# A change to a kernel

A Trainium2 kernel in raw Bass. Each change is traced through the code before it is run; then its result is given, and at the end why.

## The inputs

The reference program's inputs, by name, type and shape:

~~~text
x: float32 [2048, 64]
adj: int32 [2048, 2048]
L0_gnn_W: float32 [64, 64]
L0_gnn_a: float32 [128, 1]
L1_gnn_w_k: float32 [64, 8]
L1_gnn_w_q: float32 [64, 8]
L2_gnn_W: float32 [64, 64]
L2_gnn_a: float32 [128, 1]
L3_gnn_W: float32 [64, 64]
L3_gnn_a: float32 [128, 1]
~~~

## The kernel

This version passes the check below. Parts that the changes do not touch are left out, as marked.

~~~python
from contextlib import ExitStack
import concourse.bass as bass
from concourse import mybir
ALU = mybir.AluOpType
ACT = mybir.ActivationFunctionType
F32 = mybir.dt.float32
BF16 = mybir.dt.bfloat16
F16 = mybir.dt.float16
F8 = mybir.dt.float8e4
U8 = mybir.dt.uint8
AX_X = mybir.AxisListType.X
def graph_layers(nc, x_in, adj_in, weights_in, out, slopes):
    PART = 128
    F = 64
    N = x_in.shape[1] // F * PART
    NT = N // PART
    GT = 4
    NG = NT // GT
    GW = GT * PART
    FV = F + 1
    E = 8
    NL = 3
    LW = 2 * F + 2
    STACK = 9 * E
    STACKM = STACK + 3
    SCORE_SCALE = 1.0 / float(E) ** 0.5
    LN_EPS = 1e-5
    LENGTH_BOUND = float(F) ** 0.5 * 1.001
    HALF = F * 2
    VP = 2 * FV
    PART_SCALE = 2.0 ** 12
    LN_PART_SCALE = 12 * 0.6931471805599453
    HIDE = 2.0 ** 40
    with ExitStack() as ctx:
        def sb(name, shape, dt):
            return ctx.enter_context(nc.sbuf_tensor(name, shape, dt))
        def sem(name):
            return ctx.enter_context(nc.semaphore(name))
        adj = sb("adj", [PART, NG, NT, GW], U8)
# ... lines 40 to 48 left out
        ident = sb("ident", [PART, PART], F32)
        identb = sb("identb", [PART, PART], BF16)
        hide = sb("hide", [PART, PART], BF16)
        ones = sb("ones", [F, PART], F32)
        cst = sb("cst", [PART, 2], F32)
        powers = sb("powers", [PART, 2, GT], F32)
        xT = sb("xT", [PART, NG, GW], F32)
        sumsT = sb("sumsT", [FV, 2, GW], F32)
        r_row = sb("r_row", [PART, NG, GW], F32)
        stackT = r_row[:, :, :].rearrange("p g i -> p (g i)").bitcast(BF16).rearrange("p (w g i) -> p w g i", w=2, g=NG)
        kT, qT = stackT[0:STACKM, 0], stackT[0:STACKM, 1]
        prob16 = prob[:, :, :, :].bitcast(F16).rearrange("p g t (a i) -> p g t a i", a=2)
        val16 = val[:, :, :, :].bitcast(F16)
        hidden = adj[:, :, :, :].bitcast(F8)
        row_max = xT
        d_col = sb("d_col", [PART, NT], F32)
        b_col = sb("b_col", [PART, 2, NT], F32)
        dmax = sb("dmax", [PART, 1], F32)
        dmax1 = sb("dmax1", [1, 1], F32)
        shift = sb("shift", [PART, NL, 4], F32)
        w_norm = sb("w_norm", [PART, NL], F32)
# ... lines 70 to 80 left out
        mx = sb("mx", [PART, 3, NT], F32)
        psum = ctx.enter_context(nc.psum_tensor("psum", [PART, 8, 512], F32))
        TR, SRC, WH, MISC = 4, 5, 6, 7
        def acc(b):
            return psum[:, 2 + b % 2, 0:GT * FV].rearrange("p (t f) -> p t f", f=FV)
        def first_sums(q):
            return psum[:, q // 2, (q % 2) * VP:(q % 2) * VP + HALF + 1]
        def product_sums(k, q):
            return psum[:, k % 2, q * HALF:(q + 1) * HALF]
        def wh(b):
            return psum[:, b, 0:GT * (F + 2)].rearrange("p (t f) -> p t f", f=F + 2)
        def tiles(g):
            return slice(g * GT, (g + 1) * GT)
        SLOT = [0, 1, 0]
# ... lines 95 to 125 left out
        sums_done = sem("sums_done")
        sumsT_ready = sem("sumsT_ready")
# ... lines 128 to 138 left out
        x_ready = sem("x_ready")
        hn_ready = sem("hn_ready")
# ... lines 141 to 143 left out
        stackT_done = sem("stackT_done")
        stackT_ready = sem("stackT_ready")
        parts_step = sem("parts_step")
        hidden_ready = sem("hidden_ready")
        adj_back = sem("adj_back")
        max_scores = sem("max_scores")
        rowmax_ready = sem("rowmax_ready")
        rowmax_turned = sem("rowmax_turned")
        mx_ready = sem("mx_ready")
        m_step = sem("m_step")
        mT_done = sem("mT_done")
        mT_ready = sem("mT_ready")
        scores_done = sem("scores_done")
        exp_done = sem("exp_done")
        part_act = sem("part_act")
        part_dve = sem("part_dve")
        pa_ready = sem("pa_ready")
# ... lines 161 to 165 left out
        res_ready = sem("res_ready")
        def norm_at(layer, g):
            if layer == 0:
                return 2 * g
            if layer == "h":
                return 2 * g + 1
            return 2 * NG + (layer - 1) * NG + g
        def turn_at(al, g):
            return {0: 0, "h": 1, 1: 2, 2: 3}[al] * NG + g
        LAYER = [0, 2, 3]
        TERM = [1.0, 0.5, 0.0, 1.0 / 6.0]
        block = ctx.enter_context(nc.Block())
        @block.sync
        def _(sp):
            sp.dma_start(x[:, :, :], x_in.rearrange("p (t f) -> p t f", f=F)).then_inc(x_loaded, 16)
            sp.dma_start(wts[:, :], weights_in).then_inc(w_loaded, 16)
            for g in range(NG):
                sp.wait_ge(x_ready, 3 * NG + g + 1)
                sp.dma_start(out[:, g * GT * F:(g + 1) * GT * F],
                             x[:, tiles(g), :].rearrange("p t f -> p (t f)")).then_inc(stored, 16)
            sp.wait_ge(stored, 16 * NG)
        def norm_pool(pool, i, is_h):
            b = i % 2
            pool.wait_ge(mv_ready, i + 1)
            if is_h:
                pool.tensor_scalar(v[:, b, :], mv[:, b, :, 1], float(F), 1e-24, ALU.mult, ALU.max).then_inc(v_ready, 1)
            else:
                pool.tensor_scalar(v[:, b, :], mv[:, b, :, 1], LN_EPS, None, ALU.add).then_inc(v_ready, 1)
            pool.wait_ge(v_ready, i + 1)
            pool.tensor_tensor(rstd[:, b, :], v[:, b, :], powers[:, 0, :], ALU.pow).then_inc(rstd_ready, 1)
        @block.gpsimd
        def _(pool):
            pool.memset(ident[:, :], 0.0).then_inc(zeroed, 1)
            for g in range(NG):
                for c in range(4):
                    pool.dma_start(adj[:, g, 4 * c:4 * c + 4, :],
                                   adj_in[g, :, 4 * c * GW:(4 * c + 4) * GW].rearrange("p (t i) -> p t i", i=GW),
                                   max_dma_last_dim=8192).then_inc(adj_loaded[4 * g + c], 16)
                    if g == 0 and c == 0:
                        pool.wait_ge(zeroed, 1)
                        pool.affine_select(out=ident[:, :], in_=ident[:, :], compare_op=ALU.not_equal, fill=1.0,
                                           base=0, pattern=[[-1, PART]], channel_multiplier=1).then_inc(ident_ready, 1)
            pool.wait_ge(wnorm_ready, 1)
            pool.tensor_tensor(w_norm2[:, 1:NL], w_norm[:, 1:NL], powers[:, 1, 0:NL - 1], ALU.pow).then_inc(wnorm_ready, 1)
            pool.wait_ge(wnorm_ready, 2)
            pool.tensor_scalar(shift[:, 1:NL, 0], w_norm2[:, 1:NL], LENGTH_BOUND, 1e-6, ALU.mult, ALU.add).then_inc(bound_ready, 1)
            for g in range(NG):
                norm_pool(pool, norm_at(0, g), False)
                norm_pool(pool, norm_at("h", g), True)
            for layer in range(1, 4):
                for g in range(NG):
                    norm_pool(pool, norm_at(layer, g), False)
        def turned_act(act, n, g):
            act.wait_ge(tr_done, n + 1)
            act.activation(xT[0:F, g, :], psum[0:F, TR, :], ACT.Copy).then_inc(xT_ready, 1)
        def weights_act(act, al, g):
            k = al * NG + g
            act.wait_ge(shift_ready, 3 * (al + 1))
            act.wait_ge(d_ready, k + 1)
            act.activation(b_col[:, al % 2, tiles(g)], d_col[:, tiles(g)], ACT.Exp, bias=shift[:, al, 2:3],
                           scale=1.0 - slopes[al]).then_inc(b_ready, 1)
            act.activation(val[:, SLOT[al], tiles(g), F], d_col[:, tiles(g)], ACT.Exp, bias=shift[:, al, 3:4],
                           scale=slopes[al]).then_inc(weight_ready, 1)
        def row_act(act, al, g):
            k = al * NG + g
            act.wait_ge(src_done, k + 1)
            act.activation(r_row[:, g, :], psum[:, SRC, :], ACT.Relu, bias=shift[:, al, 1:2],
                           scale=1.0 - slopes[al]).then_inc(relu_ready, 1)
            act.wait_ge(relu_ready, k + 1)
            act.activation(r_row[:, g, :], r_row[:, g, :], ACT.Exp, scale=-1.0).then_inc(r_ready, 1)
        def elu_act(act, al, g):
            k = al * NG + g
            act.wait_ge(h_ready, k + 1)
            act.activation(e[:, k % 2], h[:, k % 2], ACT.Relu, scale=-1.0).then_inc(neg_ready, 1)
            act.wait_ge(neg_ready, k + 1)
            act.activation(e[:, k % 2], e[:, k % 2], ACT.Exp, scale=-1.0).then_inc(e_ready, 1)
        def next_inputs_act(act, al, g):
            turned_act(act, turn_at(al, g), g)
            weights_act(act, al, g)
            row_act(act, al, g)
        def hide_act(act, g):
            act.wait_ge(p_ready, (g + 1) * NT)
            for c in range(4):
                t = slice(4 * c, 4 * c + 4)
                act.activation(hidden[:, g, t, :], adj[:, g, t, :], ACT.Copy, bias=-1.0, saturate=False).then_inc(hidden_ready, 1)
        def show_act(act, g):
            for c in range(4):
                t = slice(4 * c, 4 * c + 4)
                act.activation(adj[:, g, t, :], hidden[:, g, t, :], ACT.Copy, bias=1.0).then_inc(adj_back, 1)
        def sums_act(act, k):
            act.wait_ge(sums_done, k + 1)
            if k > 1:
                act.wait_ge(acc_done, k - 1)
            act.activation(sumsT[:, k % 2, :], psum[0:FV, k % 2, :], ACT.Copy).then_inc(sumsT_ready, 1)
        def layer1_act(act):
            for g in range(NG):
                for which, dst in ((0, kT), (1, qT)):
                    act.wait_ge(stackT_done, 2 * g + which + 1)
                    act.activation(dst[0:STACKM, g, :], turned_stack(which), ACT.Copy).then_inc(stackT_ready, 1)
            for g in range(NG):
                act.wait_ge(mT_done, g + 1)
                act.activation(kT[0:STACKM, g, :], turned_stack(g % 2), ACT.Copy).then_inc(mT_ready, 1)
            for n in range(NG * NT // 2):
                act.wait_ge(scores_done, n + 1)
                act.activation(pair(n), pair(n), ACT.Exp, scale=SCORE_SCALE, bias=cst[:, 1:2]).then_inc(exp_done, 1)
                if part_by_act(n):
                    act.wait_ge(exp_done, n + 1)
                    act.activation(attention(n)[:, :, 0, :], pair(n), ACT.Copy).then_inc(part_act, 1)
            for g in range(NG):
                show_act(act, g)
            for g in range(NG):
                next_inputs_act(act, 1, g)
        def pair(n):
            return psum[:, 2 + 2 * (n % 3):4 + 2 * (n % 3), :]
        def attention(n):
            g, c = divmod(n, NT // 2)
            return prob16[:, g, 2 * c:2 * c + 2]
        def part_by_act(n):
            return n % 4 != 3
        def turned_stack(which):
            return psum[0:STACKM, [SRC, MISC][which], :].bitcast(BF16)[:, 0:GW]
        @block.scalar
        def _(act):
            act.wait_ge(consts_ready, 1)
            for g in range(NG):
                turned_act(act, turn_at(0, g), g)
            for g in range(NG):
                weights_act(act, 0, g)
            for g in range(NG):
                row_act(act, 0, g)
            for al in range(NL):
                for g in range(NG):
                    sums_act(act, al * NG + g)
                    elu_act(act, al, g)
                    if al == 0:
                        turned_act(act, turn_at("h", g), g)
                        hide_act(act, g)
                    if al == 1:
                        next_inputs_act(act, 2, g)
                if al == 0:
                    layer1_act(act)
        def block_dve(dve, al, g, jt):
            if jt == 0:
                dve.wait_ge(r_ready, al * NG + g + 1)
                if al > 0:
                    dve.wait_ge(adj_back, 4 * (g + 1))
                if al == 1:
                    dve.wait_ge(va_done, 3 * NG + g + 1)
                if al == 2:
                    dve.wait_ge(sums_done, NG + g + 1)
            if jt % GT == 0:
                dve.wait_ge(b_ready, al * NG + jt // GT + 1)
                if al == 0:
                    dve.wait_ge(adj_loaded[4 * g + jt // 4], 16)
            dve.scalar_tensor_tensor(out=prob[:, g, jt, :], in0=r_row[:, g, :], scalar=b_col[:, al % 2, jt:jt + 1],
                                     in1=adj[:, g, jt, :], op0=ALU.max, op1=ALU.mult).then_inc(p_ready, 1)
        def elu_dve(dve, al, g, step):
            k = al * NG + g
            b = k % 2
            a = acc(g)
            if step == 0:
                dve.wait_ge(acc_done, k + 1)
                dve.reciprocal(rinv[:, tiles(g)], a[:, :, F]).then_inc(rinv_ready, 1)
            if step == 1:
                dve.wait_ge(rinv_ready, k + 1)
                dve.tensor_tensor(h[:, b], a[:, :, 0:F], rinv[:, tiles(g)].unsqueeze(2).to_broadcast([PART, GT, F]),
                                  ALU.mult).then_inc(h_ready, 1)
            if step == 2:
                dve.wait_ge(h_ready, k + 1)
                dve.scalar_tensor_tensor(out=y[:, tiles(g), :], in0=h[:, b], scalar=0.0, in1=x[:, tiles(g), :],
                                         op0=ALU.max, op1=ALU.add).then_inc(y0_ready, 1)
            if step == 3:
                dve.wait_ge(e_ready, k + 1)
                dve.wait_ge(y0_ready, k + 1)
                dve.scalar_tensor_tensor(out=y[:, tiles(g), :], in0=e[:, b], scalar=-1.0, in1=y[:, tiles(g), :],
                                         op0=ALU.add, op1=ALU.add).then_inc(y_ready, 1)
        def norm_dve(dve, i, g, step, src, dst, given, count, done):
            b = i % 2
            if step == 0:
                dve.wait_ge(given, count)
                for q in range(GT):
                    last = dve.bn_stats(stats[:, b, q, :], src[:, g * GT + q, 0:F])
                last.then_inc(stats_ready, 1)
            if step == 1:
                dve.wait_ge(stats_ready, i + 1)
                for q in range(GT):
                    last = dve.bn_aggr(mv[:, b, q, :], stats[:, b, q, :])
                last.then_inc(mv_ready, 1)
            if step == 2:
                dve.wait_ge(mv_ready, i + 1)
                dve.wait_ge(rstd_ready, i + 1)
                for q in range(GT):
                    last = dve.tensor_scalar(dst[:, g * GT + q, :], src[:, g * GT + q, 0:F], mv[:, b, q, 0:1],
                                             rstd[:, b, q:q + 1], ALU.subtract, ALU.mult)
                last.then_inc(done, 1)
        def layer_norm_dve(dve, layer, g, step):
            norm_dve(dve, norm_at(layer, g), g, step, y, x, y_ready, layer * NG + g + 1, x_ready)
        def d_dve(dve, al, g):
            dve.wait_ge(wh_done, al * NG + g + 1)
            dve.tensor_copy(d_col[:, tiles(g)], wh(g if al == 0 else WH)[:, :, F + 1]).then_inc(d_ready, 1)
        def values_dve(dve, al, g):
            dve.wait_ge(weight_ready, al * NG + g + 1)
            v_g = val[:, SLOT[al], tiles(g), :]
            dve.tensor_tensor(v_g[:, :, 0:F], wh(g if al == 0 else WH)[:, :, 0:F],
                              v_g[:, :, F:F + 1].to_broadcast([PART, GT, F]), ALU.mult).then_inc(val_ready, 1)
        def split_rows_dve(dve, g):
            dve.wait_ge(hn_ready, g + 1)
            rows = y[:, tiles(g), :]
            v16 = val16[:, 1, tiles(g), :]
            dve.tensor_scalar(v16[:, :, 0:F], rows, PART_SCALE, None, ALU.mult).then_inc(parts_step, 1)
            dve.wait_ge(parts_step, 2 * g + 1)
            dve.scalar_tensor_tensor(out=v16[:, :, F:HALF], in0=rows, scalar=PART_SCALE, in1=v16[:, :, 0:F],
                                     op0=ALU.mult, op1=ALU.subtract).then_inc(parts_step, 1)
        def keys_dve(dve, g):
            src = psum[:, WH, 0:GT * 2 * E].rearrange("p (t f) -> p t f", f=2 * E)
            dve.wait_ge(kq_done, g + 1)
            n = 6 * g
            dve.tensor_copy(kq[:, 0], src).then_inc(kq_step, 1)
            for a in range(3):
                n += 1
                dve.wait_ge(kq_step, n)
                dve.tensor_copy(kq_part[:, a], kq[:, a]).then_inc(kq_step, 1)
                if a < 2:
                    n += 1
                    dve.wait_ge(kq_step, n)
                    dve.tensor_tensor(kq[:, a + 1], kq[:, a], kq_part[:, a], ALU.subtract).then_inc(kq_step, 1)
            dve.wait_ge(kq_step, n + 1)
            ks = k_stack[:, tiles(g), 0:STACK].rearrange("p t (a c e) -> p t a c e", a=3, c=3)
            qs = q_stack[:, tiles(g), 0:STACK].rearrange("p t (a c e) -> p t a c e", a=3, c=3)
            for a in range(3):
                dve.tensor_copy(ks[:, :, a, :, :], kq_part[:, a, :, 0:E].unsqueeze(2).to_broadcast([PART, GT, 3, E]))
                last = dve.tensor_copy(qs[:, :, :, a, :],
                                       kq_part[:, a, :, E:2 * E].unsqueeze(2).to_broadcast([PART, GT, 3, E]))
            last = dve.memset(q_stack[:, tiles(g), STACK:STACKM], 1.0)
            last.then_inc(stacks_ready, 1)
        def group_step_dve(dve, al, g, jt):
            if 2 <= jt < 6:
                elu_dve(dve, al, g, jt - 2)
            if jt in (6, 7, 10):
                layer_norm_dve(dve, LAYER[al], g, {6: 0, 7: 1, 10: 2}[jt])
            if al == 0 and jt in (11, 12, 14):
                norm_dve(dve, norm_at("h", g), g, {11: 0, 12: 1, 14: 2}[jt], x, y, x_ready, g + 1, hn_ready)
            if al == 0 and jt == 15:
                split_rows_dve(dve, g)
                keys_dve(dve, g)
            if al == 1 and jt == 11:
                d_dve(dve, 2, g)
            if al == 1 and jt == 12:
                values_dve(dve, 2, g)
        def product_dve(dve, n, g):
            k = n * NG + g
            b = k % 2
            rows = h[:, b]
            v16 = val16[:, n % 2, tiles(g), :]
            dve.wait_ge(va_done, k + 1)
            if n == 0:
                for c in range(2):
                    sums = psum[:, c, 0:2 * VP].rearrange("p (t f) -> p t f", f=VP)
                    dve.reciprocal(rinv[:, g * GT + 2 * c:g * GT + 2 * c + 2], sums[:, :, HALF])
                    last = dve.tensor_reduce(e[:, b, 2 * c:2 * c + 2, :], sums[:, :, 0:HALF].rearrange("p t (a f) -> p t f a", a=2),
                                             AX_X, ALU.add)
            else:
                last = dve.tensor_reduce(e[:, b], psum[:, b, :].rearrange("p (t a f) -> p t f a", t=GT, a=2), AX_X, ALU.add)
            last.then_inc(va_read, 1)
            dve.wait_ge(va_read, k + 1)
            dve.tensor_tensor(rows, e[:, b], rinv[:, tiles(g)].unsqueeze(2).to_broadcast([PART, GT, F]),
                              ALU.mult).then_inc(rows_ready, 1)
            dve.wait_ge(rows_ready, k + 1)
            if n < 3:
                dve.tensor_copy(v16[:, :, 0:F], rows).then_inc(va_part, 1)
                dve.wait_ge(va_part, k + 1)
                dve.tensor_tensor(v16[:, :, F:HALF], rows, v16[:, :, 0:F], ALU.subtract).then_inc(va_ready, 1)
            if n == 2:
                return
            before = x if n == 0 else y
            if n > 0:
                dve.wait_ge(res_ready, (NG if n == 3 else 0) + g + 1)
            dve.scalar_tensor_tensor(out=y[:, tiles(g), :], in0=rows, scalar=TERM[n] / PART_SCALE,
                                     in1=before[:, tiles(g), :], op0=ALU.mult,
                                     op1=ALU.add).then_inc(y_ready if n == 3 else res_ready, 1)
        def layer1_dve(dve):
            for n in range(NT * 2):
                jt, half = divmod(n, 2)
                scores = psum[:, 2 * (n % 4):2 * (n % 4) + 2, :]
                run = row_max[:, 2 * half:2 * half + 2, :]
                dve.wait_ge(max_scores, n + 1)
                if jt == 0:
                    dve.tensor_copy(run, scores).then_inc(rowmax_ready, 1)
                else:
                    dve.wait_ge(rowmax_ready, n - 1)
                    dve.tensor_tensor(run, scores, run, ALU.max).then_inc(rowmax_ready, 1)
            for g in range(NG):
                dve.wait_ge(rowmax_turned, g + 1)
                dve.tensor_reduce(mx[:, 0, tiles(g)], psum[:, g, :].rearrange("p (t j) -> p t j", j=PART), AX_X,
                                  ALU.max, negate=True).then_inc(mx_ready, 1)
            dve.wait_ge(mx_ready, NG)
            for a in range(3):
                if a:
                    dve.wait_ge(m_step, 2 * a)
                dve.tensor_copy(k_stack[:, :, STACK + a], mx[:, a, :]).then_inc(m_step, 1)
                if a < 2:
                    dve.wait_ge(m_step, 2 * a + 1)
                    dve.tensor_tensor(mx[:, a + 1, :], mx[:, a, :], k_stack[:, :, STACK + a],
                                      ALU.subtract).then_inc(m_step, 1)
            for n in range(NG * NT // 2):
                g, c = divmod(n, NT // 2)
                to = attention(n)
                if part_by_act(n):
                    dve.wait_ge(part_act, n + 1 - n // 4)
                else:
                    dve.wait_ge(exp_done, n + 1)
                    dve.tensor_copy(to[:, :, 0, :], pair(n)).then_inc(part_dve, 1)
                    dve.wait_ge(part_dve, n // 4 + 1)
                dve.tensor_tensor(to[:, :, 1, :], pair(n), to[:, :, 0, :], ALU.subtract).then_inc(pa_ready, 1)
                if g > 0 and c == 2:
                    product_dve(dve, 0, g - 1)
            product_dve(dve, 0, NG - 1)
            for n in range(1, 4):
                for g in range(NG):
                    product_dve(dve, n, g)
                    if n == 3:
                        for step in range(3):
                            layer_norm_dve(dve, 1, g, step)
                        d_dve(dve, 1, g)
                        values_dve(dve, 1, g)
        @block.vector
        def _(dve):
            dve.memset(ones[:, :], 1.0)
            dve.memset(cst[:, 0:1], 0.0)
            dve.memset(cst[:, 1:2], LN_PART_SCALE)
            dve.memset(powers[:, 0, :], -0.5)
            dve.memset(powers[:, 1, :], 0.5)
            dve.memset(val16[:, 1, :, HALF:HALF + 1], 1.0)
            dve.memset(k_stack[:, :, STACK:STACKM], 0.0).then_inc(consts_ready, 1)
            dve.wait_ge(w_loaded, 16)
            for al in range(NL):
                o = al * LW + 2 * F
                dve.tensor_copy(w_ext[:, al, 0:F], wts[:, al * LW:al * LW + F])
                dve.tensor_copy(a_rep[al][:, 0:PART], wts[:, o:o + 1].to_broadcast([F, PART]))
                last = dve.tensor_copy(a_rep[al][:, PART:PART + 2], wts[:, o:o + 2])
            last.then_inc(arep_ready, 1)
            dve.wait_ge(wa_done, 1)
            for al in range(NL):
                wa = psum[0:F, 5 + al, 0:PART + 2]
                dve.tensor_copy(w_src[:, al, :], wa[:, 0:PART])
                last = dve.tensor_copy(w_ext[:, al, F:F + 2], wa[:, PART:PART + 2])
            last.then_inc(wcopy_ready, 1)
            dve.wait_ge(wcopy_ready, 1)
            dve.tensor_tensor(w_dst2[:, :], w_ext[:, :, F + 1], w_ext[:, :, F + 1], ALU.mult).then_inc(wsq_ready, 1)
            dve.wait_ge(ident_ready, 1)
            dve.tensor_scalar(hide[:, :], ident[:, :], HIDE, None, ALU.mult)
            dve.tensor_copy(identb[:, :], ident[:, :]).then_inc(consts_ready, 1)
            dve.wait_ge(wnorm_done, 1)
            dve.tensor_copy(w_norm[:, 1:NL], psum[:, MISC, 256:256 + NL - 1]).then_inc(wnorm_ready, 1)
            for g in range(NG):
                d_dve(dve, 0, g)
            dve.wait_ge(d_ready, NG)
            dve.tensor_reduce(dmax[:, :], d_col[:, :], AX_X, ALU.max).then_inc(dmax_part, 1)
            dve.wait_ge(dmax_turned, 1)
            dve.tensor_reduce(dmax1[:, :], psum[0:1, MISC, 0:PART], AX_X, ALU.max).then_inc(dmax_one, 1)
            dve.wait_ge(dmax_spread, 1)
            dve.tensor_copy(shift[:, 0, 0:1], psum[:, MISC, 384:385]).then_inc(dmax_ready, 1)
            dve.wait_ge(dmax_ready, 1)
            for al in range(NL):
                if al == 1:
                    dve.wait_ge(bound_ready, 1)
                c = shift[:, al, 0:1]
                dve.tensor_scalar(shift[:, al, 1:2], c, 1.0 - slopes[al], None, ALU.mult).then_inc(shift_ready, 1)
                dve.tensor_scalar(shift[:, al, 2:3], c, slopes[al] - 1.0, None, ALU.mult).then_inc(shift_ready, 1)
                dve.tensor_scalar(shift[:, al, 3:4], c, -slopes[al], None, ALU.mult).then_inc(shift_ready, 1)
            for g in range(NG):
                values_dve(dve, 0, g)
            for al in range(NL):
                for g in range(NG):
                    for jt in range(NT):
                        block_dve(dve, al, g, jt)
                        if g > 0:
                            group_step_dve(dve, al, g - 1, jt)
                        elif al == 2:
                            group_step_dve(dve, 1, NG - 1, jt)
                if al != 1:
                    for jt in range(NT):
                        group_step_dve(dve, al, NG - 1, jt)
                if al == 0:
                    layer1_dve(dve)
        def turn_pe(pe, n, src, g, given, count):
            pe.wait_ge(given, count)
            if n > 0:
                pe.wait_ge(xT_ready, n)
            for q in range(GT):
                last = pe.transpose(psum[0:F, TR, q * PART:(q + 1) * PART], src[:, g * GT + q, 0:F], ident[:, :])
            last.then_inc(tr_done, 1)
        def wh_pe(pe, al, g):
            k = al * NG + g
            pe.wait_ge(xT_ready, turn_at(al, g) + 1)
            if al > 0 and g > 0:
                pe.wait_ge(val_ready, k)
# ... lines 563 to 566 left out
        def src_pe(pe, al, g):
            k = al * NG + g
            if k > 0:
                pe.wait_ge(relu_ready, k)
            pe.matmul(psum[:, SRC, :], w_src[:, al, :], xT[0:F, g, :], start=True, stop=True).then_inc(src_done, 1)
        def group_pe(pe, al, g):
            if al == 0:
                turn_pe(pe, turn_at("h", g), y, g, hn_ready, g + 1)
                pe.wait_ge(xT_ready, turn_at("h", g) + 1)
                if g > 0:
                    pe.wait_ge(stacks_ready, g)
                for q in range(GT):
                    last = pe.matmul(psum[:, WH, q * 2 * E:(q + 1) * 2 * E], xT[0:F, g, q * PART:(q + 1) * PART],
                                     wts[:, NL * LW:NL * LW + 2 * E], start=(q == 0), stop=(q == GT - 1),
                                     skip_group_check=True)
                last.then_inc(kq_done, 1)
            if al == 1:
                turn_pe(pe, turn_at(2, g), x, g, x_ready, 2 * NG + g + 1)
                wh_pe(pe, 2, g)
                src_pe(pe, 2, g)
        def turn_back_pe(pe, k):
            pe.wait_ge(sumsT_ready, k + 1)
            if k > 1:
                pe.wait_ge(h_ready, k - 1)
            for q in range(GT):
                last = pe.transpose(acc(k)[:, q, :], sumsT[:, k % 2, q * PART:(q + 1) * PART], ident[0:FV, 0:FV])
            last.then_inc(acc_done, 1)
        def group_sums_pe(pe, al, g):
            k = al * NG + g
            for jt in range(NT):
                pe.wait_ge(p_ready, k * NT + jt + 1)
                if jt % GT == 0:
                    pe.wait_ge(val_ready, al * NG + jt // GT + 1)
                if jt == 0 and al == 0:
                    pe.wait_ge(val_ready, NG)
                if jt == 0 and al == 1:
                    pe.wait_ge(va_read, 4 * NG)
                if jt == 0 and k > 1:
                    pe.wait_ge(sumsT_ready, k - 1)
                last = pe.matmul(psum[0:FV, k % 2, :], val[:, SLOT[al], jt, :], prob[:, g, jt, :],
                                 start=(jt == 0), stop=(jt == NT - 1))
                if jt == 1 and (g > 0 or al == 2):
                    turn_back_pe(pe, k - 1)
                if jt == (14 if al == 0 else 10):
                    if g > 0:
                        group_pe(pe, al, g - 1)
                    elif al == 2:
                        group_pe(pe, 1, NG - 1)
            last.then_inc(sums_done, 1)
            if g == NG - 1 and al != 1:
                turn_back_pe(pe, k)
        def turn_stack_pe(pe, which, g, stack):
            for q in range(GT):
                last = pe.transpose(turned_stack(which)[:, q * PART:(q + 1) * PART], stack[:, g * GT + q, :], identb[:, :])
            return last
        def layer1_pe(pe):
# ... lines 623 to 630 left out
            pe.wait_ge(stackT_ready, 2 * NG)
            pe.wait_ge(hidden_ready, 4 * NG)
            for n in range(NT * 2):
                jt, half = divmod(n, 2)
                if n == 0:
                    pe.wait_ge(h_ready, NG)
                if n > 3:
                    pe.wait_ge(rowmax_ready, n - 3)
                for a in range(2):
                    last = scores_pe(pe, psum[:, 2 * (n % 4) + a, :], jt, 2 * half + a, STACK)
                last.then_inc(max_scores, 1)
            pe.wait_ge(rowmax_ready, 2 * NT)
            for g in range(NG):
                for q in range(GT):
                    last = pe.transpose(psum[:, g, q * PART:(q + 1) * PART], row_max[:, g, q * PART:(q + 1) * PART],
                                        ident[:, :])
                last.then_inc(rowmax_turned, 1)
            for g in range(NG):
                pe.wait_ge(m_step, 5)
                if g > 1:
                    pe.wait_ge(mT_ready, g - 1)
                turn_stack_pe(pe, g % 2, g, k_stack).then_inc(mT_done, 1)
            pe.wait_ge(mT_ready, NG)
            pairs = NT // 2
            for n in range(NG * pairs + 2):
                if n < NG * pairs:
                    if n > 2:
                        pe.wait_ge(pa_ready, n - 2)
                    for a in range(2):
                        last = scores_pe(pe, psum[:, 2 + 2 * (n % 3) + a, :], 2 * (n % pairs) + a, n // pairs, STACKM)
                    last.then_inc(scores_done, 1)
                if n >= 2:
                    g, c = divmod(n - 2, pairs)
                    pe.wait_ge(pa_ready, n - 1)
                    if c == 0 and g > 0:
                        pe.wait_ge(va_read, g)
                    for jt in (2 * c, 2 * c + 1):
                        for q in range(GT):
                            for a in range(2):
                                last = pe.matmul(first_sums(q), prob16[:, g, jt, a, q * PART:(q + 1) * PART],
# ... lines 671 to 674 left out
            for n in range(1, 4):
                for g in range(NG):
                    k = n * NG + g
                    pe.wait_ge(va_read, max(k - 1, NG))
                    for q in range(GT):
                        for jt in range(NT):
# ... lines 681 to 683 left out
                                last = pe.matmul(product_sums(k, q), prob16[:, g, jt, a, q * PART:(q + 1) * PART],
                                                 val16[:, (n + 1) % 2, jt, 0:HALF], start=(q == 0 and jt == 0 and a == 0),
                                                 stop=(jt == NT - 1 and a == 1), skip_group_check=True)
                    last.then_inc(va_done, 1)
                    if n == 3 and g > 0:
                        inputs_pe(pe, 1, g - 1)
            inputs_pe(pe, 1, NG - 1)
        def scores_pe(pe, to, jt, g, rows):
            pe.matmul(to, hide[:, :], hidden[:, g, jt, :], start=True, stop=False)
            return pe.matmul(to, qT[0:rows, jt // GT, (jt % GT) * PART:(jt % GT + 1) * PART], kT[0:rows, g, :],
                             start=False, stop=True)
        def inputs_pe(pe, al, g):
            turn_pe(pe, turn_at(al, g), x, g, x_ready, NG * (LAYER[al] - 1) + g + 1)
            wh_pe(pe, al, g)
            src_pe(pe, al, g)
        @block.tensor
        def _(pe):
            pe.wait_ge(arep_ready, 1)
            pe.wait_ge(w_loaded, 16)
            for al in range(NL):
                last = pe.matmul(psum[0:F, 5 + al, 0:PART + 2], wts[:, al * LW + F:al * LW + 2 * F], a_rep[al],
                                 start=True, stop=True)
            last.then_inc(wa_done, 1)
            pe.wait_ge(ident_ready, 1)
            pe.wait_ge(x_loaded, 16)
            pe.wait_ge(wcopy_ready, 1)
            for g in range(NG):
                turn_pe(pe, turn_at(0, g), x, g, x_loaded, 16)
                wh_pe(pe, 0, g)
            pe.wait_ge(wsq_ready, 1)
            pe.wait_ge(consts_ready, 1)
            pe.matmul(psum[:, MISC, 256:256 + NL - 1], ones[:, :], w_dst2[:, 1:NL], start=True, stop=True).then_inc(wnorm_done, 1)
            pe.wait_ge(dmax_part, 1)
            pe.wait_ge(wnorm_ready, 1)
            pe.transpose(psum[0:1, MISC, 0:PART], dmax[:, :], ident[:, :]).then_inc(dmax_turned, 1)
            pe.wait_ge(dmax_one, 1)
            pe.matmul(psum[:, MISC, 384:385], ones[0:1, :], dmax1[:, :], start=True, stop=True).then_inc(dmax_spread, 1)
            for g in range(NG):
                src_pe(pe, 0, g)
            for al in range(NL):
                for g in range(NG):
                    group_sums_pe(pe, al, g)
                if al == 0:
                    group_pe(pe, 0, NG - 1)
                    layer1_pe(pe)
def kernel(x, adj, L0_gnn_W, L0_gnn_a, L1_gnn_w_k, L1_gnn_w_q, L2_gnn_W, L2_gnn_a, L3_gnn_W, L3_gnn_a):
# ... lines 730 to 745 left out
    args = [nc.dram_tensor(name, a.shape, _mybir.dt.from_np(a.dtype), kind="ExternalInput").ap()
            for name, a in arrays.items()]
    out = nc.dram_tensor("out_rows", x_rows.shape, _mybir.dt.float32, kind="ExternalOutput").ap()
# ... lines 749 to 752 left out
~~~

## The check

Each version is built for the chip and then run in the instruction-level simulator with its race detector on. The run must end, and the outputs must be finite and agree with the reference within bounds. A version can fail by a data race, a semaphore race, a deadlock, NaN or inf, wrong values, a read of memory that it has not written, or a refusal by the build. The simulator fills memory that was never written with NaN and refuses most reads of bytes that still belong to an earlier tile.

## Change 1, to the kernel above

~~~diff
--- before.py
+++ after.py
@@ -26,10 +26,12 @@
     SCORE_SCALE = 1.0 / float(E) ** 0.5
     LN_EPS = 1e-5
     LENGTH_BOUND = float(F) ** 0.5 * 1.001
+    BEHIND = 3
     HALF = F * 2
     VP = 2 * FV
     PART_SCALE = 2.0 ** 12
     LN_PART_SCALE = 12 * 0.6931471805599453
+    ROUNDING = 2.0 ** -8
     HIDE = 2.0 ** 40
     with ExitStack() as ctx:
         def sb(name, shape, dt):
@@ -53,14 +55,16 @@
         cst = sb("cst", [PART, 2], F32)
         powers = sb("powers", [PART, 2, GT], F32)
         xT = sb("xT", [PART, NG, GW], F32)
-        sumsT = sb("sumsT", [FV, 2, GW], F32)
+        sumsT = sb("sumsT", [PART, 2, GW], F32)
         r_row = sb("r_row", [PART, NG, GW], F32)
         stackT = r_row[:, :, :].rearrange("p g i -> p (g i)").bitcast(BF16).rearrange("p (w g i) -> p w g i", w=2, g=NG)
         kT, qT = stackT[0:STACKM, 0], stackT[0:STACKM, 1]
         prob16 = prob[:, :, :, :].bitcast(F16).rearrange("p g t (a i) -> p g t a i", a=2)
         val16 = val[:, :, :, :].bitcast(F16)
         hidden = adj[:, :, :, :].bitcast(F8)
-        row_max = xT
+        row_max = xT[:, :, :].rearrange("p g i -> p (g i)").bitcast(BF16)[:, 0:N].rearrange("p (g i) -> p g i", g=NG)
+        max_stage = sumsT[:, :, :].bitcast(BF16).rearrange("p s (a i) -> p s a i", a=2)
+        att_stage = [xT[:, 0:2, :], xT[:, 2:4, :], sumsT[:, :, :]]
         d_col = sb("d_col", [PART, NT], F32)
         b_col = sb("b_col", [PART, 2, NT], F32)
         dmax = sb("dmax", [PART, 1], F32)
@@ -147,9 +151,12 @@
         hidden_ready = sem("hidden_ready")
         adj_back = sem("adj_back")
         max_scores = sem("max_scores")
+        max_copied = sem("max_copied")
         rowmax_ready = sem("rowmax_ready")
         rowmax_turned = sem("rowmax_turned")
         mx_ready = sem("mx_ready")
+        mx_low = sem("mx_low")
+        mx_up = sem("mx_up")
         m_step = sem("m_step")
         mT_done = sem("mT_done")
         mT_ready = sem("mT_ready")
@@ -256,32 +263,54 @@
             act.wait_ge(sums_done, k + 1)
             if k > 1:
                 act.wait_ge(acc_done, k - 1)
-            act.activation(sumsT[:, k % 2, :], psum[0:FV, k % 2, :], ACT.Copy).then_inc(sumsT_ready, 1)
+            act.activation(sumsT[0:FV, k % 2, :], psum[0:FV, k % 2, :], ACT.Copy).then_inc(sumsT_ready, 1)
         def layer1_act(act):
             for g in range(NG):
                 for which, dst in ((0, kT), (1, qT)):
                     act.wait_ge(stackT_done, 2 * g + which + 1)
                     act.activation(dst[0:STACKM, g, :], turned_stack(which), ACT.Copy).then_inc(stackT_ready, 1)
+            for n in range(NT * 2):
+                if not copied_by_act(n):
+                    continue
+                jt, half = divmod(n, 2)
+                act.wait_ge(max_scores, n + 1)
+                if jt == 0:
+                    to = row_max[:, 2 * half:2 * half + 2, :]
+                else:
+                    to = max_stage[:, copies(n) % 2]
+                    if copies(n) > 4:
+                        act.wait_ge(rowmax_ready, nth_copied(copies(n) - 2) - 1)
+                act.activation(to, max_pair(n), ACT.Copy).then_inc(max_copied, 1)
             for g in range(NG):
                 act.wait_ge(mT_done, g + 1)
                 act.activation(kT[0:STACKM, g, :], turned_stack(g % 2), ACT.Copy).then_inc(mT_ready, 1)
             for n in range(NG * NT // 2):
                 act.wait_ge(scores_done, n + 1)
-                act.activation(pair(n), pair(n), ACT.Exp, scale=SCORE_SCALE, bias=cst[:, 1:2]).then_inc(exp_done, 1)
+                if n > 2:
+                    act.wait_ge(pa_ready, n - 2)
+                act.activation(att_stage[n % 3], pair(n), ACT.Exp, scale=SCORE_SCALE, bias=cst[:, 1:2]).then_inc(exp_done, 1)
                 if part_by_act(n):
                     act.wait_ge(exp_done, n + 1)
-                    act.activation(attention(n)[:, :, 0, :], pair(n), ACT.Copy).then_inc(part_act, 1)
+                    act.activation(attention(n)[:, :, 0, :], att_stage[n % 3], ACT.Copy).then_inc(part_act, 1)
             for g in range(NG):
                 show_act(act, g)
             for g in range(NG):
                 next_inputs_act(act, 1, g)
+        def max_pair(n):
+            return psum[:, 2 * (n % 4):2 * (n % 4) + 2, :]
+        def copied_by_act(n):
+            return n % 4 != 3
+        def copies(n):
+            return n + 1 - (n + 1) // 4
+        def nth_copied(i):
+            return i - 1 + (i - 1) // 3
         def pair(n):
             return psum[:, 2 + 2 * (n % 3):4 + 2 * (n % 3), :]
         def attention(n):
             g, c = divmod(n, NT // 2)
             return prob16[:, g, 2 * c:2 * c + 2]
         def part_by_act(n):
-            return n % 4 != 3
+            return n % 2 == 1
         def turned_stack(which):
             return psum[0:STACKM, [SRC, MISC][which], :].bitcast(BF16)[:, 0:GW]
         @block.scalar
@@ -293,17 +322,20 @@
                 weights_act(act, 0, g)
             for g in range(NG):
                 row_act(act, 0, g)
-            for al in range(NL):
+            for g in range(NG):
+                sums_act(act, g)
+                if g > 0:
+                    turned_act(act, turn_at("h", g - 1), g - 1)
+                elu_act(act, 0, g)
+                hide_act(act, g)
+            turned_act(act, turn_at("h", NG - 1), NG - 1)
+            layer1_act(act)
+            for al in range(1, NL):
                 for g in range(NG):
                     sums_act(act, al * NG + g)
                     elu_act(act, al, g)
-                    if al == 0:
-                        turned_act(act, turn_at("h", g), g)
-                        hide_act(act, g)
                     if al == 1:
                         next_inputs_act(act, 2, g)
-                if al == 0:
-                    layer1_act(act)
         def block_dve(dve, al, g, jt):
             if jt == 0:
                 dve.wait_ge(r_ready, al * NG + g + 1)
@@ -398,20 +430,34 @@
                                        kq_part[:, a, :, E:2 * E].unsqueeze(2).to_broadcast([PART, GT, 3, E]))
             last = dve.memset(q_stack[:, tiles(g), STACK:STACKM], 1.0)
             last.then_inc(stacks_ready, 1)
-        def group_step_dve(dve, al, g, jt):
-            if 2 <= jt < 6:
-                elu_dve(dve, al, g, jt - 2)
-            if jt in (6, 7, 10):
-                layer_norm_dve(dve, LAYER[al], g, {6: 0, 7: 1, 10: 2}[jt])
-            if al == 0 and jt in (11, 12, 14):
-                norm_dve(dve, norm_at("h", g), g, {11: 0, 12: 1, 14: 2}[jt], x, y, x_ready, g + 1, hn_ready)
-            if al == 0 and jt == 15:
+        BESIDE = {6: "elu0", 7: "elu1", 8: "elu2", 9: "elu3", 10: "norm0", 11: "norm1", 13: "norm2",
+                  14: "unit0", 15: "unit1", 17: "unit2", 18: "split", 19: "d", 20: "values and keys"}
+        BESIDE_EARLY = {4: "elu0", 5: "elu1", 6: "elu2", 7: "elu3", 8: "norm0", 9: "norm1", 10: "norm2",
+                        11: "d, values"}
+        def group_step_dve(dve, al, g, at):
+            what = (BESIDE_EARLY if al == 1 and g == NG - 1 else BESIDE).get(at, "")
+            step = int(what[-1]) if what[-1:].isdigit() else 0
+            if what.startswith("elu"):
+                elu_dve(dve, al, g, step)
+            if what.startswith("norm"):
+                layer_norm_dve(dve, LAYER[al], g, step)
+            if al == 0 and what.startswith("unit"):
+                norm_dve(dve, norm_at("h", g), g, step, x, y, x_ready, g + 1, hn_ready)
+            if al == 0 and what == "split":
                 split_rows_dve(dve, g)
+            if al == 0 and "keys" in what:
                 keys_dve(dve, g)
-            if al == 1 and jt == 11:
+            if al == 1 and what.startswith("d"):
                 d_dve(dve, 2, g)
-            if al == 1 and jt == 12:
+            if al == 1 and "values" in what:
                 values_dve(dve, 2, g)
+        def blocks_dve(dve, first, groups):
+            for n in range(first, (len(groups) + 2) * NT):
+                if n < len(groups) * NT:
+                    block_dve(dve, *groups[n // NT], n % NT)
+                for k, (al, g) in enumerate(groups):
+                    if n >= (k + 1) * NT:
+                        group_step_dve(dve, al, g, n - (k + 1) * NT)
         def product_dve(dve, n, g):
             k = n * NG + g
             b = k % 2
@@ -446,19 +492,30 @@
         def layer1_dve(dve):
             for n in range(NT * 2):
                 jt, half = divmod(n, 2)
-                scores = psum[:, 2 * (n % 4):2 * (n % 4) + 2, :]
                 run = row_max[:, 2 * half:2 * half + 2, :]
-                dve.wait_ge(max_scores, n + 1)
                 if jt == 0:
-                    dve.tensor_copy(run, scores).then_inc(rowmax_ready, 1)
+                    continue
+                if copied_by_act(n):
+                    dve.wait_ge(max_copied, copies(n))
+                    scores = max_stage[:, copies(n) % 2]
                 else:
-                    dve.wait_ge(rowmax_ready, n - 1)
-                    dve.tensor_tensor(run, scores, run, ALU.max).then_inc(rowmax_ready, 1)
+                    dve.wait_ge(max_scores, n + 1)
+                    scores = max_pair(n)
+                if jt == 1:
+                    dve.wait_ge(max_copied, copies(n - 2))
+                else:
+                    dve.wait_ge(rowmax_ready, n - 3)
+                dve.tensor_tensor(run, scores, run, ALU.max).then_inc(rowmax_ready, 1)
             for g in range(NG):
                 dve.wait_ge(rowmax_turned, g + 1)
-                dve.tensor_reduce(mx[:, 0, tiles(g)], psum[:, g, :].rearrange("p (t j) -> p t j", j=PART), AX_X,
-                                  ALU.max, negate=True).then_inc(mx_ready, 1)
+                dve.tensor_reduce(mx[:, 0, tiles(g)], psum[:, g, 0:GW // 2].bitcast(BF16).rearrange("p (t j) -> p t j", j=PART),
+                                  AX_X, ALU.max, negate=True).then_inc(mx_ready, 1)
             dve.wait_ge(mx_ready, NG)
+            dve.tensor_scalar(mx[:, 1, :], mx[:, 0, :], 1.0 - ROUNDING, None, ALU.mult).then_inc(mx_low, 1)
+            dve.wait_ge(mx_low, 1)
+            dve.scalar_tensor_tensor(out=mx[:, 0, :], in0=mx[:, 0, :], scalar=1.0 + ROUNDING, in1=mx[:, 1, :],
+                                     op0=ALU.mult, op1=ALU.min).then_inc(mx_up, 1)
+            dve.wait_ge(mx_up, 1)
             for a in range(3):
                 if a:
                     dve.wait_ge(m_step, 2 * a)
@@ -471,13 +528,13 @@
                 g, c = divmod(n, NT // 2)
                 to = attention(n)
                 if part_by_act(n):
-                    dve.wait_ge(part_act, n + 1 - n // 4)
+                    dve.wait_ge(part_act, n // 2 + 1)
                 else:
                     dve.wait_ge(exp_done, n + 1)
-                    dve.tensor_copy(to[:, :, 0, :], pair(n)).then_inc(part_dve, 1)
-                    dve.wait_ge(part_dve, n // 4 + 1)
-                dve.tensor_tensor(to[:, :, 1, :], pair(n), to[:, :, 0, :], ALU.subtract).then_inc(pa_ready, 1)
-                if g > 0 and c == 2:
+                    dve.tensor_copy(to[:, :, 0, :], att_stage[n % 3]).then_inc(part_dve, 1)
+                    dve.wait_ge(part_dve, n // 2 + 1)
+                dve.tensor_tensor(to[:, :, 1, :], att_stage[n % 3], to[:, :, 0, :], ALU.subtract).then_inc(pa_ready, 1)
+                if g > 0 and c == BEHIND - 1:
                     product_dve(dve, 0, g - 1)
             product_dve(dve, 0, NG - 1)
             for n in range(1, 4):
@@ -488,6 +545,8 @@
                             layer_norm_dve(dve, 1, g, step)
                         d_dve(dve, 1, g)
                         values_dve(dve, 1, g)
+                        for jt in range(g * GT, (g + 1) * GT):
+                            block_dve(dve, 1, 0, jt)
         @block.vector
         def _(dve):
             dve.memset(ones[:, :], 1.0)
@@ -535,19 +594,9 @@
                 dve.tensor_scalar(shift[:, al, 3:4], c, -slopes[al], None, ALU.mult).then_inc(shift_ready, 1)
             for g in range(NG):
                 values_dve(dve, 0, g)
-            for al in range(NL):
-                for g in range(NG):
-                    for jt in range(NT):
-                        block_dve(dve, al, g, jt)
-                        if g > 0:
-                            group_step_dve(dve, al, g - 1, jt)
-                        elif al == 2:
-                            group_step_dve(dve, 1, NG - 1, jt)
-                if al != 1:
-                    for jt in range(NT):
-                        group_step_dve(dve, al, NG - 1, jt)
-                if al == 0:
-                    layer1_dve(dve)
+            blocks_dve(dve, 0, [(0, g) for g in range(NG)])
+            layer1_dve(dve)
+            blocks_dve(dve, NT, [(al, g) for al in (1, 2) for g in range(NG)])
         def turn_pe(pe, n, src, g, given, count):
             pe.wait_ge(given, count)
             if n > 0:
@@ -589,7 +638,7 @@
             if k > 1:
                 pe.wait_ge(h_ready, k - 1)
             for q in range(GT):
-                last = pe.transpose(acc(k)[:, q, :], sumsT[:, k % 2, q * PART:(q + 1) * PART], ident[0:FV, 0:FV])
+                last = pe.transpose(acc(k)[:, q, :], sumsT[0:FV, k % 2, q * PART:(q + 1) * PART], ident[0:FV, 0:FV])
             last.then_inc(acc_done, 1)
         def group_sums_pe(pe, al, g):
             k = al * NG + g
@@ -605,14 +654,20 @@
                     pe.wait_ge(sumsT_ready, k - 1)
                 last = pe.matmul(psum[0:FV, k % 2, :], val[:, SLOT[al], jt, :], prob[:, g, jt, :],
                                  start=(jt == 0), stop=(jt == NT - 1))
+                if jt == NT - 1:
+                    last.then_inc(sums_done, 1)
                 if jt == 1 and (g > 0 or al == 2):
                     turn_back_pe(pe, k - 1)
-                if jt == (14 if al == 0 else 10):
-                    if g > 0:
-                        group_pe(pe, al, g - 1)
-                    elif al == 2:
-                        group_pe(pe, 1, NG - 1)
-            last.then_inc(sums_done, 1)
+                if al == 0 and jt == 2 and g > 1:
+                    group_pe(pe, 0, g - 2)
+                if al == 1 and jt == 11 and g == 0:
+                    inputs_pe(pe, 1, NG - 1)
+                if al == 1 and jt == 14 and g > 0:
+                    group_pe(pe, 1, g - 1)
+                if al == 2 and jt == 11 and g == 0:
+                    group_pe(pe, 1, NG - 1)
+            if g == NG - 1 and al == 0:
+                group_pe(pe, 0, NG - 2)
             if g == NG - 1 and al != 1:
                 turn_back_pe(pe, k)
         def turn_stack_pe(pe, which, g, stack):
@@ -634,16 +689,18 @@
                 jt, half = divmod(n, 2)
                 if n == 0:
                     pe.wait_ge(h_ready, NG)
-                if n > 3:
-                    pe.wait_ge(rowmax_ready, n - 3)
+                if n > 3 and copied_by_act(n - 4):
+                    pe.wait_ge(max_copied, copies(n - 4))
+                elif n > 3:
+                    pe.wait_ge(rowmax_ready, n - 5)
                 for a in range(2):
-                    last = scores_pe(pe, psum[:, 2 * (n % 4) + a, :], jt, 2 * half + a, STACK)
+                    last = scores_pe(pe, max_pair(n)[:, a, :], jt, 2 * half + a, STACK)
                 last.then_inc(max_scores, 1)
-            pe.wait_ge(rowmax_ready, 2 * NT)
+            pe.wait_ge(rowmax_ready, 2 * NT - 2)
             for g in range(NG):
                 for q in range(GT):
-                    last = pe.transpose(psum[:, g, q * PART:(q + 1) * PART], row_max[:, g, q * PART:(q + 1) * PART],
-                                        ident[:, :])
+                    last = pe.transpose(psum[:, g, :].bitcast(BF16)[:, q * PART:(q + 1) * PART],
+                                        row_max[:, g, q * PART:(q + 1) * PART], identb[:, :])
                 last.then_inc(rowmax_turned, 1)
             for g in range(NG):
                 pe.wait_ge(m_step, 5)
@@ -652,16 +709,16 @@
                 turn_stack_pe(pe, g % 2, g, k_stack).then_inc(mT_done, 1)
             pe.wait_ge(mT_ready, NG)
             pairs = NT // 2
-            for n in range(NG * pairs + 2):
+            for n in range(NG * pairs + BEHIND):
                 if n < NG * pairs:
                     if n > 2:
-                        pe.wait_ge(pa_ready, n - 2)
+                        pe.wait_ge(exp_done, n - 2)
                     for a in range(2):
-                        last = scores_pe(pe, psum[:, 2 + 2 * (n % 3) + a, :], 2 * (n % pairs) + a, n // pairs, STACKM)
+                        last = scores_pe(pe, pair(n)[:, a, :], 2 * (n % pairs) + a, n // pairs, STACKM)
                     last.then_inc(scores_done, 1)
-                if n >= 2:
-                    g, c = divmod(n - 2, pairs)
-                    pe.wait_ge(pa_ready, n - 1)
+                if n >= BEHIND:
+                    g, c = divmod(n - BEHIND, pairs)
+                    pe.wait_ge(pa_ready, n - BEHIND + 1)
                     if c == 0 and g > 0:
                         pe.wait_ge(va_read, g)
                     for jt in (2 * c, 2 * c + 1):
@@ -687,7 +744,6 @@
                     last.then_inc(va_done, 1)
                     if n == 3 and g > 0:
                         inputs_pe(pe, 1, g - 1)
-            inputs_pe(pe, 1, NG - 1)
         def scores_pe(pe, to, jt, g, rows):
             pe.matmul(to, hide[:, :], hidden[:, g, jt, :], start=True, stop=False)
             return pe.matmul(to, qT[0:rows, jt // GT, (jt % GT) * PART:(jt % GT + 1) * PART], kT[0:rows, g, :],
~~~

### Trace

1. Hunks in order.
   - Constants `BEHIND`, `ROUNDING`.
   - `sumsT` goes from 65 to 128 partitions. `row_max` becomes a bf16 view of the first half of `xT`. `max_stage` (bf16 on `sumsT`) and `att_stage` (on `xT`, `sumsT`) are new.
   - Semaphores `max_copied`, `mx_low`, `mx_up`.
   - ACT: `sumsT[0:FV]`, copies of score pairs, Exp into `att_stage`, `part_by_act` on odd n, layer 0 loop with `turned_act("h")` one group late.
   - DVE: `BESIDE` schedules, `blocks_dve`, new row maximum, widened `mx`, early `block_dve(1, 0, jt)`.
   - PE: `sums_done` on the last matmul, `group_pe` moved, bf16 transposes of `row_max`, wait on `exp_done`, `BEHIND` lag, `inputs_pe(1, NG-1)` moved.
   - Left out: lines 623-630, 671-674 and 681-683 of `layer1_pe`, and part of `wh_pe`. They are not guessed at.

2. Shapes. The code's slot counts give NT=16, NG=4, N=2048. `xT` holds 2048 f32, so `row_max` takes 2048 bf16, which are the bytes of `xT[:, 0:2]`. `max_stage` is [128,2,2,512]; each slot fits a [128,2,512] pair. All three `att_stage` views are [128,2,512] f32. The Trainium skill says an SBUF allocation's later dims run along the partition; these views keep partition as dim 0. `sumsT` keeps the same bytes per partition.

3. Row maximum counts. ACT copies n=0,1,2,4,5,6,8...; `copies` gives 1,2,3,4,5,6,7 and `nth_copied` inverts it (3→2, 4→4). DVE's `rowmax_ready` starts at n=2, so op n leaves n-1. Copy 5 (n=5, slot 1) waits `nth_copied(3)-1`=1, the reader of copy 3 in slot 1. DVE n=4 waits 1 = op 2, the same half; n=2 waits `max_copied` 1, n=3 waits 2. PE n=4 waits `max_copied` 1 for banks 0-1; n=7 waits `rowmax_ready` 2, DVE's read of n=3. The end value is 30 = `2 * NT - 2`. No cycle: each wait names a smaller n.

4. Can copies overwrite live `xT` or `sumsT`? They follow `max_scores`, issued by PE after `group_pe(0,3)` and `turn_back_pe(3)`; matmuls complete in order, as the Trainium skill states for TensorE. Those reads are over.

5. Are the bf16 transposes legal? `psum[:, g, :].bitcast(BF16)[:, q*PART:...]` packs 512 elements into the first 1 KiB; DVE reads `0:GW // 2` f32 words, the same bytes. Runs are even and aligned, which the Trainium skill requires for 2-byte transposes. Input and `identb` are both bf16.

6. Does the rounded maximum break Exp? bf16 rounding is at most 2^-9 relative. `mx[:,0]` is -max; the minimum of it times (1±2^-8) is at or below minus the true maximum for either sign. Exp stays at or below 2^12, within f16, and the row sum divides the shift out. In-place `mx` steps wait on `mx_low`, `mx_up`, then `m_step`.

7. Attention loop. Exp n waits `pa_ready` n-2, the reader of n-3 in the same stage. PE scores n wait `exp_done` n-2, so the pair's banks are drained. Odd n: `part_act` n//2+1 (n=1→1, n=31→16). Even n: `part_dve` n//2+1 (0→1, 2→2). First writes to stages 0 and 2 alias `row_max` and `max_stage`; they follow `scores_done`, behind `m_step` and all DVE maxima and PE transposes.

8. Lag of 3. At n=8g+2 PE finishes group g-1 (c=7) after `pa_ready` 8g; DVE runs `product_dve(0, g-1)` after its op n=8g+2. PE n=8g+3 issues scores on `exp_done` 8g+1, then waits `va_read` g, which that product supplies. The last pairs drain at n=32..34 and DVE's final product follows its loop.

9. Layer 0 cycle test. PE `group_pe(0,0)` at g=2, jt=2 needs `hn_ready` 1: `unit2` of k=0 at n=33. ACT runs `turned_act(h,0)` after `sums_act(1)`; DVE `keys` for 0 is at n=36, and jt=2's block is n=34. For g=3: `hn_ready` 2 at n=49, keys at n=52. After the sums, `group_pe(0,2)` needs `hn_ready` 3 (n=65), then keys n=68, then `turn_back_pe(3)` feeds elu0 at n=70. ACT order `sums_act(3)`, `turned_act(h,2)`, `elu_act(0,3)` matches. The final `group_pe(0,3)` gets `hn_ready` 4 at n=81; keys n=84. Norm steps stay in order of i because each group's fall 16 later.

10. Moved `inputs_pe(1,3)`. DVE's `d_dve(1,3)` waits `wh_done` 8, now produced inside `group_sums_pe(1,0)` after jt=11. Are 12 blocks out by then? Groups 0,1,2 of the n=3 loop issue jt 0-11, before product(3,3). PE jt=0 wants `va_read` 16, given by product(3,3) ahead of `d_dve(1,3)`. jt=8 needs `val_ready` 7, from `values_dve(1,2)`. `x_ready` 8 comes from the norm before `d_dve`. It closes.

11. Do early blocks overwrite `prob`? `block_dve(1,0,0)` waits `va_done` 13, the last product reading `prob16[:, 0]`. `r_ready` 5 needs `inputs_pe(1,0)`, issued after product(3,1), whose `va_read` 12 is already met. `adj_back` 4 comes from ACT, whose `show_act` follows Exp 31 and hence all reads of `hidden`. `turned_act` rewriting `xT` follows `x_ready`, after every `att_stage` read.

12. Layer 2 onward. `blocks_dve(dve, NT, ...)` starts at (1,1). `group_pe(1,0)` at sums (1,1) jt=14 needs `x_ready` 9 at n=29; the jt=14 block is n=30. `d_dve(2,0)` at n=35 lets ACT reach `sums_act(5)`, which `turn_back_pe(5)` awaits; DVE first needs that at n=38. The same holds one group on (51 against 54).

13. Tightest spot: (1,3) on `BESIDE_EARLY`. At n=67 `d_dve(2,2)`; at n=68 `values_dve(2,2)` runs before elu0 of (1,3), as k order gives. ACT then does `sums_act(7)`, PE `turn_back_pe(7)` in sums (2,0) jt=1. Norm2 at n=74 gives `x_ready` 12; block jt=11 is n=75, issued before `d_dve(2,3)` in the same trip. PE after jt=11 runs `group_pe(1,3)`, giving `wh_done` 12. Block jt=12 (n=76) wants `b_ready` 12, which ACT supplies after `d_ready` 12. No wait is left unmet.

14. WAR in these groups. `prob[:, 0]` for al=2 waits `sums_done` 5, attached to the jt=15 matmul itself. `val` slot 0 for al=2 was last read by n=3 products, before `wh_done` 9. `WH` for (2,0) follows `val_ready` 8, taken at jt=12 of sums (1,0). `sums_act(4)` rewrites `sumsT` after `sums_done` 5, behind all `att_stage[2]` readers. The tail runs to n=159, so (2,3) finishes its norm at n=141, and PE ends with `turn_back_pe(11)`.

15. Weighing. No fault was found. The riskiest new access is the interlocked `inputs_pe(1, NG-1)` and `block_dve(1, 0, jt)`, closed by `if al == 1 and jt == 11 and g == 0` against twelve blocks already issued. Residual risk lies in the tolerance and unseen lines. The forecast is a pass.

Verdict before the run: it passes the check (chance of passing: 88 in 100).

### Result

The version passed the check.

## Why change 1 passed

A near version deadlocked:

~~~text
DeadlockException: Deadlock detected!
simulate(): machine quiescent with 16 timeline(s) still parked — deadlock:
  Core 0: DVE waits for ACT, ACT waits for PE, PE waits for DVE.
  Core 0: DVE is stuck at I-1715 (TensorScalarPtr, kernel.py:352): b_ready (Sem142) is 1
~~~

From that version to this one:

~~~diff
--- before.py
+++ after.py
@@ -431,18 +431,24 @@
             last = dve.memset(q_stack[:, tiles(g), STACK:STACKM], 1.0)
             last.then_inc(stacks_ready, 1)
+        BESIDE = {6: "elu0", 7: "elu1", 8: "elu2", 9: "elu3", 10: "norm0", 11: "norm1", 13: "norm2",
+                  14: "unit0", 15: "unit1", 17: "unit2", 18: "split", 19: "d", 20: "values and keys"}
+        BESIDE_EARLY = {4: "elu0", 5: "elu1", 6: "elu2", 7: "elu3", 8: "norm0", 9: "norm1", 10: "norm2",
+                        11: "d, values"}
         def group_step_dve(dve, al, g, at):
-            if 6 <= at < 10:
-                elu_dve(dve, al, g, at - 6)
-            if at in (10, 11, 13):
-                layer_norm_dve(dve, LAYER[al], g, {10: 0, 11: 1, 13: 2}[at])
-            if al == 0 and at in (14, 15, 17):
-                norm_dve(dve, norm_at("h", g), g, {14: 0, 15: 1, 17: 2}[at], x, y, x_ready, g + 1, hn_ready)
-            if al == 0 and at == 18:
+            what = (BESIDE_EARLY if al == 1 and g == NG - 1 else BESIDE).get(at, "")
+            step = int(what[-1]) if what[-1:].isdigit() else 0
+            if what.startswith("elu"):
+                elu_dve(dve, al, g, step)
+            if what.startswith("norm"):
+                layer_norm_dve(dve, LAYER[al], g, step)
+            if al == 0 and what.startswith("unit"):
+                norm_dve(dve, norm_at("h", g), g, step, x, y, x_ready, g + 1, hn_ready)
+            if al == 0 and what == "split":
                 split_rows_dve(dve, g)
-            if al == 0 and at == 20:
+            if al == 0 and "keys" in what:
                 keys_dve(dve, g)
-            if al == 1 and at == 19:
+            if al == 1 and what.startswith("d"):
                 d_dve(dve, 2, g)
-            if al == 1 and at == 20:
+            if al == 1 and "values" in what:
                 values_dve(dve, 2, g)
         def blocks_dve(dve, first, groups):
@@ -659,5 +665,5 @@
                 if al == 1 and jt == 14 and g > 0:
                     group_pe(pe, 1, g - 1)
-                if al == 2 and jt == 14 and g == 0:
+                if al == 2 and jt == 11 and g == 0:
                     group_pe(pe, 1, NG - 1)
             if g == NG - 1 and al == 0:
~~~

The pass is closest to breaking at the join of al=1 and al=2. `blocks_dve` runs block (2,0,12) at n=76, where `dve.wait_ge(b_ready, al * NG + jt // GT + 1)` asks for 12. That count needs `d_dve(2,3)`, which needs `group_pe(1,3)` on the PE.

`BESIDE_EARLY` places `norm2` at n=74 and `11: "d, values"` at n=75. PE starts `group_pe` after `jt == 11`, whose block is also issued at n=75, before the group step. So each engine finds its input already issued.

The near version put the norm's last step at 13 (n=77) and `d_dve` at 19 (n=83), both after block 76, with PE at `jt == 14`. DVE then waits for `b_ready` 12. ACT likely sits in `turned_act` for `tr_done`. PE likely sits on `p_ready` 141 for jt=12. This is the message's ring DVE, ACT, PE.

Both edits are needed: with PE left at `jt == 14`, `d_dve` at n=75 would wait for PE, which would wait for later blocks (not run).

The message prints `b_ready` as 1, where the count before group (2,3) gives 11; the printed text does not explain this. The rule comes from the code's waits.

On a chip. No chip run of this version is shown, and a pass in the simulator leaves that open.

The trace in hindsight. The forecast was right. Step 13 decided it: recounted, n=74 for `norm2`, n=75 for block jt=11 and then `d_dve`, n=76 for the wait on `b_ready` 12. Step 15 named an earlier junction, `inputs_pe(1, NG-1)`, as riskiest; the near version broke at step 13's.

Step 6 is false in "bf16 rounding is at most 2^-9 relative": with 7 stored mantissa bits it is at most 2^-8. The guard `ROUNDING = 2.0 ** -8` just covers that, so its conclusion holds.

Step 3's "each wait names a smaller n" holds for the waits that it lists but not for all: ACT's and DVE's waits on `max_scores` and DVE's on `max_copied, copies(n)` name the same n. Those run one way, from PE to ACT to DVE, so there is still no cycle.

Step 8 uses `va_done` for the first product, whose lines are left out. Steps 10, 13 and 14 rest partly on `wh_pe`, also partly left out. The result settles the tolerance doubt for the check's inputs.

To carry over. When work for the next layer is interleaved with blocks on one in-order engine, number the trips across the layer boundary and check that every producer of a block's wait, on all engines in the loop, is issued ahead of that block, in an earlier trip or before it in the same trip.
